# A change to a kernel

A Trainium2 kernel in raw Bass. Each change is traced through the code before it is run; then its result is given, and at the end why.

## The inputs

From the reference program:

~~~python
kernel_name = 'mk_xattn_ffn_d2_seqx_r8_496b78'
~~~

The reference program's inputs, by name, type and shape:

~~~text
x: float32 [64, 64, 256]
ctx_2048: float32 [64, 64, 256]
mask_BxS2_ik0: int32 [64, 64]
L0_xattn_W_q: float32 [64, 512]
L0_xattn_W_kv: float32 [64, 1024]
L0_xattn_W_out: float32 [512, 64]
L0_xattn_b_out: float32 [64]
L0_ffn_gate_w: float32 [16, 256]
L0_ffn_w1: float32 [16, 64, 256]
L0_ffn_w2: float32 [16, 256, 64]
L0_ffn_w3: float32 [16, 64, 256]
L0_ffn_ws_gate: float32 [256, 256]
L0_ffn_ws_up: float32 [256, 256]
L0_ffn_ws_down: float32 [256, 256]
L0_ffn_shared_gate_w: float32 [1, 256]
L1_xattn_Wq: float32 [256, 256]
L1_xattn_bq: float32 [256]
L1_xattn_Wk: float32 [256, 256]
L1_xattn_bk: float32 [256]
L1_xattn_Wv: float32 [256, 256]
L1_xattn_bv: float32 [256]
L1_xattn_Wo: float32 [256, 256]
L1_xattn_bo: float32 [256]
L1_xattn_ln_gamma: float32 [256]
L1_xattn_ln_beta: float32 [256]
L1_xattn_residual_scale: float32 []
L1_ffn_gate_w: float32 [32, 256]
L1_ffn_gate_b: float32 [32]
L1_ffn_w_gate: float32 [32, 256, 128]
L1_ffn_b_gate: float32 [32, 128]
L1_ffn_w_up: float32 [32, 256, 128]
L1_ffn_b_up: float32 [32, 128]
L1_ffn_w_down: float32 [32, 128, 256]
L1_ffn_b_down: float32 [32, 256]
~~~

## The kernel

This version passes the check below. Parts that the changes do not touch are left out, as marked.

~~~python
import concourse.bass as bass
from concourse import mybir
from contextlib import ExitStack
F32 = mybir.dt.float32
BF16 = mybir.dt.bfloat16
I32 = mybir.dt.int32
ALU = mybir.AluOpType
ACT = mybir.ActivationFunctionType
AX = mybir.AxisListType
P = 128
B, S, H = 64, 64, 256
T = B * S
NT = T // P
KT = H // P
EPS = 1e-5
A_HEADS = 8
# ... lines 17 to 38 stand in the diff
    def __call__(self, name, shape, dt=F32):
        words = 1
        for n in shape[1:]:
            words *= n
        first = self.used
        self.used += words
        view = self.whole[0:shape[0], first:first + words]
        if dt != F32:
            view = view.bitcast(dt)
        if len(shape) == 2:
            return view
        dims = dict(zip("abcdef", shape[1:]))
        return view.rearrange(f"p ({' '.join(dims)}) -> p {' '.join(dims)}", **dims)
class Stages:
    def __init__(self, ctx, nc, name, words):
        self.ctx, self.nc = ctx, nc
        self.semaphores = []
        ctx.callback(self.clear)
        self.arena = ctx.enter_context(nc.sbuf_tensor(f"{name}_arena", [P, words], F32))
        self.banks = ctx.enter_context(nc.psum_tensor(f"{name}_banks", [P, 8, 512], F32))
    def clear(self):
        self.nc.clear_and_free_semaphores(self.semaphores)
        self.nc.all_engine_barrier()
    def retire(self, count):
        self.nc.clear_and_free_semaphores(self.semaphores[:count])
        del self.semaphores[:count]
class Stage:
    def __init__(self, stages, name, arena=None):
        self.stages, self.nc, self.name = stages, stages.nc, name
        self.arena = stages.arena if arena is None else arena
        self.used = [0]
    def part(self, name):
        part = Stage(self.stages, name, self.arena)
        part.used = self.used
        return part
    def sbuf(self, name, shape, dt=F32):
        if dt != F32:
            return self.stages.ctx.enter_context(self.nc.sbuf_tensor(f"{self.name}_{name}", shape, dt))
        words = 1
        for n in shape[1:]:
            words *= n
        first = self.used[0]
        self.used[0] += words
        view = self.arena[0:shape[0], first:first + words]
        if len(shape) == 2:
            return view
        dims = dict(zip("abcdef", shape[1:]))
        return view.rearrange(f"p ({' '.join(dims)}) -> p {' '.join(dims)}", **dims)
    def bank(self, first, count=1):
        return self.stages.banks[:, first, :] if count == 1 else self.stages.banks[:, first:first + count, :]
    def sem(self, name):
# ... lines 90 to 139 stand in the diff
    ph = Stage(stages, "attn0")
    ph.used[0] = first
    x_sb, a_dup, b_dup, ctx_d, ident = sb["x"], sb["a_dup"], sb["b_dup"], sb["ctx_d"], sb["ident"]
    xn = ph.sbuf("xn", [P, 2, A_N])
    total = ph.sbuf("row_sum", [P, 1])
# ... lines 145 to 160 left out
    loaded = [ph.sem("tile_loaded0"), ph.sem("tile_loaded1")]
# ... lines 162 to 172 left out
    def done(eng, s, it, per, index):
        if isinstance(it, int):
            if it * per + index >= 0:
                eng.wait_ge(s, it * per + index + 1)
        else:
            eng.wait_ge(s, it * per + (index + 1))
# ... lines 179 to 184 left out
    def tile_loaded(eng, it, t):
        eng.wait_ge(loaded[t % 2], 32 * (t // 2 + 1))
    def rows_loaded(eng, t):
        eng.wait_ge(x_loaded[t % 3], 16 * (t // 3 + 1))
# ... lines 189 to 194 left out
    def _(sp):
        def load(it, t):
            tile = it * 2 + t
            for c in range(2):
                sp.dma_start(ctx_d[c * S:(c + 1) * S, t % 2, :, :],
                             ins["ctx"][bass.ds(tile * 2, 2), :, :].rearrange("b s n -> s b n"))\
                  .then_inc(loaded[t % 2], 16)
        def load_rows(t):
            sp.dma_start(x_sb[:, bass.ds(t, 1), :].rearrange("p a n -> p (a n)"),
# ... lines 204 to 212 stand in the diff
            step_done(sp, s_made, 0, 2 * TILE * t + 2 * TILE - 1)
            load(0, t + 2)
            if t + 3 < NT:
                load_rows(t + 3)
    @block.tensor
    def _(pe):
        def queries_values(it, p):
            t, c = p // TILE, p % TILE
            kt, part = c % KT, c // KT
# ... lines 222 to 233 stand in the diff
                                        b_dup[half, part * A_N:(part + 1) * A_N], start=True, stop=True)
            last.then_inc(qv_made, 1)
        def scores(it, n):
            p, b = n // 2, n % 2
            pair_done(pe, q_ready, it, p)
            step_done(pe, exp_ready, it, n - 2)
            for qt in range(2):
                for h in range(2):
                    half = slice(h * S, (h + 1) * S)
                    last = nc.tensor.matmul(ps_s[:, b, 2 * h + qt, :], q_sb[half, p % 2, b, qt * P:(qt + 1) * P],
                                            ctx_d[half, p // TILE % 2, b, :], start=True, stop=True)
            last.then_inc(s_made, 1)
        def transposes(it, n):
# ... lines 247 to 252 stand in the diff
                        half = slice(d * S, (d + 1) * S)
                        last = nc.tensor.transpose(ps_t[:, d, kt, c * S:(c + 1) * S],
                                                   prob[half, n % 4, c, kt * P:(kt + 1) * P], ident[half, half])
            last.then_inc(t_made, 1)
        def outputs(it, p):
# ... lines 258 to 262 left out
            for h in range(2):
                head = p % TILE * 2 + h
                for kt in range(KT):
                    for b in range(2):
                        last = nc.tensor.matmul(ps_qo[b * S:(b + 1) * S, 0, 0:A_N],
                                                vb[:, p // TILE % 2, kt, b, head * S:(head + 1) * S],
                                                prob_t[:, p % 2, b, kt, 2 * h:2 * h + 2, :],
                                                start=(h == 0 and kt == 0), stop=(h == 1 and kt == KT - 1))
            last.then_inc(o_made, 1)
        def period(it, r):
            if exists(it, r + 1):
# ... lines 274 to 279 stand in the diff
                transposes(it, 2 * r)
            if exists(it, r - 1):
                outputs(it, r - 1)
            if exists(it, r):
# ... lines 284 to 286 left out
    def _(act):
# ... lines 288 to 291 left out
        def copy_values(it, v):
            t, c = v // TILE, v % TILE
            kt, part = c % KT, c // KT
# ... lines 295 to 310 left out
        def norm_apply(it, t):
# ... lines 312 to 314 left out
            nc.scalar.activation(xn[:, t % 2, :], tile, ACT.Identity, bias=shift[:, 0:1], scale=rstd[:, 0:1])\
                .then_inc(xn_ready, 1)
        def exps(it, n):
            step_done(act, max_ready, it, n)
            step_done(act, t_made, it, n - 4)
            step_done(act, rsum_ready, it, n - 2)
            for c in range(4):
# ... lines 322 to 327 stand in the diff
                copy_values(it, r + 2)
            if r % TILE == 1 and exists(it, r + TILE - 1):
                norm_apply(it, r // TILE + 1)
            for b in range(2):
# ... lines 332 to 340 left out
    def _(dve):
# ... lines 342 to 349 left out
        def copy_transposed(it, n):
            step_done(dve, t_made, it, n)
            pair_done(dve, o_made, it, n // 2 - 2)
            nc.vector.tensor_copy(prob_t[:, n // 2 % 2, n % 2, :, :, :].rearrange("p k c (d s) -> p d (k c) s", d=2),
                                  ps_t[:, :, :, :].rearrange("p d k (c s) -> p d (k c) s", s=S)).then_inc(t_ready, 1)
        def residual(it, p):
            tile = x_sb[:, bass.ds(it * 2 + p // TILE, 1), :].rearrange("p a n -> p (a n)")
# ... lines 357 to 362 stand in the diff
                nc.vector.tensor_tensor(tile, ps_qo[:, 0, 0:A_N], tile, ALU.add).then_inc(x_ready, 1)
        def period(it, r):
            if exists(it, r + 1):
                maxima(it, 2 * r + 2)
# ... lines 367 to 370 left out
                reciprocals(it, 2 * r + 2)
            if exists(it, r - 1) and r < TOTAL:
                residual(it, r - 1)
            if exists(it, r):
# ... lines 375 to 380 stand in the diff
    def _(pool):
        def normalise(it, n):
            step_done(pool, rsum_ready, it, n)
            nc.gpsimd.tensor_tensor(prob[:, n % 4, :, :], prob[:, n % 4, :, :],
                                    rsum[:, n % 2, :].unsqueeze(2).to_broadcast([P, 4, A_N]),
                                    ALU.mult).then_inc(prob_ready, 1)
        def mean(it, t):
            tile_done(pool, total_ready, it, t)
            tile_done(pool, shift_ready, it, t - 1)
            nc.gpsimd.tensor_tensor(negmean[:, :], total[:, :], over_n[:, 0:1], ALU.mult).then_inc(mean_ready, 1)
        def inverse_deviation(it, t):
            tile_done(pool, squares_ready, it, t)
            tile_done(pool, rstd_ready, it, t - 1)
# ... lines 394 to 399 stand in the diff
            tile_done(pool, rstd_ready, it, t)
            nc.gpsimd.tensor_tensor(shift[:, :], negmean[:, :], rstd[:, :], ALU.mult).then_inc(shift_ready, 1)
# ... lines 402 to 407 stand in the diff
                mean(it, r // TILE + 2)
            if r % TILE == 0 and exists(it, r + TILE):
                inverse_deviation(it, r // TILE + 1)
                mean_shift(it, r // TILE + 1)
# ... lines 412 to 414 left out
    def finished(eng):
        pair_done(eng, x_ready, 0, TOTAL - 1)
    return ending[0], finished
# ... lines 418 to 423 left out
class Moe:
    def __init__(self, nc, name, experts, top, inner):
        self.name, self.E, self.K, self.I = name, experts, top, inner
        self.CAP = T + P
        self.NB = (T * top + experts * (P - 1)) // P + 1
        self.NB += -self.NB % 8
        self.spare = self.NB - T * top // P
        assert self.spare * P <= self.CAP
        rows = experts * self.CAP + self.spare * P
        self.rows_in = nc.dram_tensor(name + "_rows_in", (rows, RW), F32, kind="Internal").ap()
        self.by_token = nc.dram_tensor(name + "_by_token", (DUMP + P, H), F32, kind="Internal").ap()
    def tables(self, ctx, nc, views=None):
        def sbt(name, shape, dt):
            if views is not None and dt != BF16:
                return views(name, shape, dt)
            return ctx.enter_context(nc.sbuf_tensor(self.name + name, shape, dt))
        E, K = self.E, self.K
        self.place = sbt("_place", [P, NG, K, GT], I32)
        self.weight = sbt("_weight", [P, NG, K, GT], F32)
        self.chosen = sbt("_chosen", [P, NT, K], F32)
        self.iota = sbt("_iota", [P, GT * K, E], F32)
        self.region = sbt("_region", [P, GT, E], F32)
        self.total = sbt("_total", [P, E], BF16)
        self.block_expert = sbt("_block_expert", [1, self.NB], I32)
        self.block_row = sbt("_block_row", [1, self.NB], I32)
        self.pad_row = sbt("_pad_row", [1, E], I32)
def zero_operands(ph, block, nc, sb, w_down0, inner):
    zeroed = ph.sem("operands_zeroed")
    @block.vector
    def _(dve):
# ... lines 454 to 467 stand in the diff
        nc.gpsimd.memset(sb["zeros"][:, :], 0.0).then_inc(made, 1)
        nc.gpsimd.iota(sb["block_iota"][:, :], pattern=[[1, 256]], base=0, channel_multiplier=0,
                       allow_small_or_imprecise_dtypes=True).then_inc(made, 1)
        pool.wait_ge(made, 5)
        nc.gpsimd.affine_select(out=sb["before"][:, :], in_=sb["before"][:, :], compare_op=ALU.is_gt, fill=0.0,
                                base=0, pattern=[[1, P]], channel_multiplier=-1).then_inc(made, 1)
        nc.gpsimd.affine_select(out=sb["upto"][:, :], in_=sb["upto"][:, :], compare_op=ALU.is_ge, fill=0.0,
                                base=0, pattern=[[1, P]], channel_multiplier=-1).then_inc(made, 1)
        for m in moes:
            nc.gpsimd.iota(m.iota[:, :, :], pattern=[[0, GT * m.K], [1, m.E]], base=0, channel_multiplier=0,
                           allow_small_or_imprecise_dtypes=True).then_inc(made, 1)
            nc.gpsimd.iota(m.region[:, :, :], pattern=[[0, GT], [m.CAP, m.E]], base=0, channel_multiplier=0,
                           allow_small_or_imprecise_dtypes=True).then_inc(made, 1)
            nc.gpsimd.iota(m.place[:, :, :, :], pattern=[[GT * P * m.K, NG], [1, m.K], [P * m.K, GT]], base=0,
                           channel_multiplier=m.K).then_inc(made, 1)
            nc.gpsimd.memset(m.total[:, :], 0.0).then_inc(made, 1)
# ... lines 484 to 496 stand in the diff
class Tables:
    def __init__(self, ph, m, bias):
        E, NB = m.E, m.NB
        self.bias = bias
        self.first = ph.sbuf("first_blocks", [E, NB])
        self.of_block = ph.sbuf("expert_of_block", [E, NB])
        self.bias_made = ph.sem("block_bias_made")
        self.count = ph.sbuf("count", [E, 4])
        self.count_i = ph.sbuf("count_i", [E, 1], I32)
        self.blocks = ph.sbuf("blocks", [E, 1])
        self.below = ph.sbuf("below", [E, NB])
        self.row = ph.sbuf("row", [1, 3, NB])
        self.pe_done = ph.sem("tables_products")
        self.dve_done = ph.sem("tables_steps")
        self.tables_ready = ph.sem("tables_ready")
        self.padded = [ph.sem("padding_written0"), ph.sem("padding_written1")]
class Entered:
    def __init__(self, m, tb, later_written, later_count):
        self.m, self.tb, self.later_written, self.later_count = m, tb, later_written, later_count
    def tables(self, eng):
        eng.wait_ge(self.tb.dve_done, 9 if self.tb.bias is None else 12)
    def __call__(self, pool):
        self.tables(pool)
        if self.tb.bias is not None:
            pool.wait_ge(self.tb.bias_made, 2)
        for padding_written in self.tb.padded:
            pool.wait_ge(padding_written, 16 * (self.m.E // 2))
        pool.wait_ge(self.later_written, self.later_count)
def table_products(nc, sb, m, tb, ps):
    E, NB = m.E, m.NB
    def counts(pe):
        nc.tensor.matmul(ps[0][0:E, 0:1], m.total[:, :], sb["ones"][:, 0:1], start=True, stop=True)
        nc.tensor.matmul(ps[1][0:1, 0:E], sb["ones"][:, 0:1], m.total[:, :], start=True, stop=True).then_inc(tb.pe_done, 1)
    def ends(pe):
        pe.wait_ge(tb.dve_done, 4)
        nc.tensor.matmul(ps[2][0:E, 0:1], sb["upto"][0:E, 0:E], tb.blocks[:, :], start=True, stop=True).then_inc(tb.pe_done, 1)
    def blocks_below(pe):
        pe.wait_ge(tb.dve_done, 5)
        nc.tensor.matmul(ps[3][0:1, 0:NB], sb["onesf"][0:E, 0:1], tb.below[:, :], start=True, stop=True)
        nc.tensor.matmul(ps[3][0:1, 256:256 + NB], tb.blocks[:, :], tb.below[:, :], start=True, stop=True).then_inc(tb.pe_done, 1)
    return counts, ends, blocks_below
def table_steps(nc, sb, m, tb, ps):
    E, NB = m.E, m.NB
    count, count_i, blocks, below, row = tb.count, tb.count_i, tb.blocks, tb.below, tb.row
    pe_done, dve_done, tables_ready = tb.pe_done, tb.dve_done, tb.tables_ready
    def sizes(dve):
        dve.wait_ge(pe_done, 1)
        nc.vector.tensor_scalar(count[:, 0:1], ps[0][0:E, 0:1], float(P - 1), None, ALU.add).then_inc(dve_done, 1)
        nc.vector.tensor_tensor(m.pad_row[:, :], ps[1][0:1, 0:E], m.region[0:1, 0, :], ALU.add).then_inc(tables_ready, 1)
# ... lines 546 to 551 left out
    def blocks_before(dve):
        dve.wait_ge(pe_done, 2)
        nc.vector.tensor_copy(count[:, 1:2], ps[2][0:E, 0:1]).then_inc(tables_ready, 1)
        dve.wait_ge(tables_ready, 2)
        nc.vector.tensor_scalar(below[:, :], sb["block_iota"][0:E, 0:NB], count[:, 1:2], None, ALU.is_ge).then_inc(dve_done, 1)
    def rows(dve):
        dve.wait_ge(pe_done, 3)
        nc.vector.tensor_scalar(m.block_expert[:, :], ps[3][0:1, 0:NB], float(E - 1), None, ALU.min).then_inc(dve_done, 1)
        nc.vector.tensor_scalar(row[:, 0, :], ps[3][0:1, 0:NB], float(m.CAP), None, ALU.mult).then_inc(dve_done, 1)
        nc.vector.tensor_tensor(row[:, 1, :], sb["block_iota"][0:1, 0:NB], ps[3][0:1, 256:256 + NB], ALU.subtract).then_inc(dve_done, 1)
# ... lines 562 to 577 left out
    def _(act):
        pad(act, mybir.EngineType.Activation, 1)
    @block.sync
    def _(sp):
        pad(sp, mybir.EngineType.SP, 0)
        for s in tb.padded:
            sp.wait_ge(s, 16 * (E // 2))
def block_tables(block, nc, sb, m, tb, ps, counts_final):
    E, NB = m.E, m.NB
# ... lines 587 to 591 left out
    def _(pe):
        counts_final(pe)
        counts(pe)
        ends(pe)
        blocks_below(pe)
        if tb.bias is not None:
            pe.wait_ge(dve_done, 12)
            for u in range(2):
                last = nc.tensor.matmul(ps[0][0:m.I, u * 256:u * 256 + NB], tb.bias[:, u, :], tb.of_block[:, :], start=True, stop=True)
            last.then_inc(tb.bias_made, 1)
    @block.vector
    def _(dve):
        sizes(dve)
        blocks_before(dve)
        rows(dve)
        if tb.bias is not None:
            nc.vector.tensor_tensor(count[:, 2:3], count[:, 1:2], blocks[:, :], ALU.subtract).then_inc(dve_done, 1)
            dve.wait_ge(dve_done, 10)
            nc.vector.tensor_scalar(tb.first[:, :], sb["block_iota"][0:E, 0:NB], count[:, 2:3], None, ALU.is_ge).then_inc(dve_done, 1)
            dve.wait_ge(dve_done, 11)
            nc.vector.tensor_tensor(tb.of_block[:, :], tb.first[:, :], below[:, :], ALU.subtract).then_inc(dve_done, 1)
            dve.wait_ge(tb.bias_made, 1)
            nc.vector.tensor_copy(m.block_bias[:, :, :], ps[0][0:m.I, :].rearrange("p (u n) -> p u n", u=2)[:, :, 0:NB])\
                .then_inc(tb.bias_made, 1)
            dve.wait_ge(tb.bias_made, 2)
    table_pads(block, nc, sb, m, tb)
ALPHA, LIMIT = 1.702, 7.0
def experts(stages, block, nc, sb, m, w_gu, w_down, bias, entered):
    NB, I = m.NB, m.I
    HALVES = P // I
    BODY, RING, OUTS, TAILS = 6, 4, 8, 16
    ph = Stage(stages, f"{m.name}_experts")
# ... lines 624 to 626 left out
    gate = ph.sbuf("gate", [P, 2, 2 // HALVES, P])
# ... lines 628 to 655 left out
    def half(b):
# ... lines 657 to 659 left out
    def block_experts(engine_type):
        loaded = {}
        def of_pair(it, r):
            first = r // 2 * 2
# ... lines 664 to 670 left out
    def _(sp):
        top = m.E * m.CAP + (m.spare - 1) * P
        entered.tables(sp)
        def load(r):
            _, at = nc.values_load_multi_w_load_instructions(
                m.block_row[0:1, 2 * r:2 * r + 2], (mybir.EngineType.SP,), min_val=0,
                max_val=top, skip_runtime_bounds_check_because="block_tables makes rows of whole blocks")
            if r == 0:
                sp.wait_ge(opened, 1)
            if r >= BODY:
                sp.wait_ge(tails_kept, r - BODY + 1)
            for b in range(2):
                sp.dma_start(rows[:, r % BODY, b, :], m.rows_in[bass.ds(at[b], P), :]).then_inc(rows_loaded[r % BODY], 16)
        for r in range(NP):
            load(r)
# ... lines 686 to 804 left out
    def _(pool):
        for s in dict.fromkeys((x_made, x_ready, w_ready, gu_made, gate_ready, gu_used, function_ready, a_ready, y_made, y_ready)):
            pool.sem_inc(s, LD)
        entered(pool)
        pool.sem_inc(opened, 1)
        def store(it, r):
            done(pool, y_ready, it, r)
            pool.sem_inc(passed, 1)
            for b in range(2):
                place = dest[:, r % TAILS, b:b + 1].bitcast(I32)
                pool.indirect_dma_start(m.by_token, bass.IndirectOffsetOnAxis(ap=place, axis=0),
                                        outs[:, r % OUTS, b, :], None, bounds_check=T * m.K - 1, oob_is_err=False)\
                    .then_inc(rows_stored[r % OUTS], 16)
        for r in range(NP):
            store(0, r)
# ... lines 820 to 823 left out
class Routing:
    def __init__(self, ph, nc, sb, m, wg, bias):
        ph = ph.part(f"{m.name}_routing")
        E, K = m.E, m.K
        self.nc, self.sb, self.m, self.wg, self.bias = nc, sb, m, wg, bias
# ... lines 829 to 834 left out
        self.mask = ph.sbuf("mask", [P, GT, E], BF16)
# ... lines 836 to 840 left out
        self.ps = ph.bank(7)
# ... lines 842 to 848 left out
        self.steps = ph.sem("routing_steps")
# ... lines 850 to 868 left out
    def choose(self, dve, it, q, done):
        nc, m, K, E = self.nc, self.m, self.m.K, self.m.E
        done(dve, self.logits_made, it, q)
        ps = self.ps[:, 0:GT * self.W].rearrange("p (j e) -> p j e", j=GT)
# ... lines 873 to 921 left out
        nc, sb, m, E = self.nc, self.sb, self.m, self.m.E
# ... lines 923 to 925 left out
            nc.tensor.matmul(out, sb["before"][:, :], self.mask[:, j, :], start=True, stop=False)
# ... lines 927 to 931 left out
        nc, m, K, E = self.nc, self.m, self.m.K, self.m.E
# ... lines 933 to 980 left out
def shared_expert(stages, block, nc, sb, m, w, last_residual, finished, retired, later, later_written, written_before):
    ph = Stage(stages, "shared")
    DEPTH = 4
# ... lines 984 to 1018 left out
    def _(sp):
        sp.wait_ge(opened, 1)
        sp.wait_ge(later_written, written_before)
        for into, source in later:
            sp.dma_start(into, source).then_inc(later_written, 16)
# ... lines 1024 to 1194 left out
def norm_statistics(nc, dve, x_sb, it, q, stats, mv, vare, norm_steps, passed):
    base = it * 6 + 3 * q
    for j in range(GT):
        last = nc.vector.bn_stats(stats[:, j, :], x_sb[:, bass.ds((it * 2 + q) * GT + j, 1), :].rearrange("p a n -> p (a n)"))
# ... lines 1199 to 1202 left out
        last = nc.vector.bn_aggr(mv[:, j, :], stats[:, j, :])
# ... lines 1204 to 1209 left out
    nc.gpsimd.tensor_tensor(rstd[:, :], vare[:, :], sb["minus_half"][:, 0:1].to_broadcast([P, GT]), ALU.pow)\
# ... lines 1211 to 1215 left out
        last = nc.vector.tensor_scalar(xn[:, j, 0:H],
                                       x_sb[:, bass.ds((it * 2 + q) * GT + j, 1), :].rearrange("p a n -> p (a n)"),
                                       mv[:, j, 0:1], rstd[:, j:j + 1], ALU.subtract, ALU.mult)
    last.then_inc(xn_ready, 1)
C_HEADS = 16
C_DH = H // C_HEADS
C_HALF = C_HEADS // KT
VW = C_DH + 1
def attention1(stages, block, nc, ins, sb, before, before_stored, retired, m, w, region, later, later_written, written_before):
    ph = Stage(stages, "attn1")
    x_sb, ident = sb["x"], sb["ident"]
# ... lines 1227 to 1235 left out
    first = ph.used[0]
# ... lines 1237 to 1262 left out
    loaded = [ph.sem("ct_loaded0"), ph.sem("ct_loaded1")]
# ... lines 1264 to 1281 left out
    BODY = 2 * GT
# ... lines 1283 to 1437 left out
    def _(act):
# ... lines 1439 to 1458 left out
        def copy_values(it, r, u):
            use_done(act, bank_made, it, u)
            tdone(act, pv_made, it, r - 4)
            for b in range(2):
                half = slice(b * S, (b + 1) * S)
# ... lines 1464 to 1523 left out
    def _(dve):
# ... lines 1525 to 1547 left out
        def normalise(it, r):
            tdone(dve, pv_made, it, r)
            ps = ps_pv[:, 0:C_HALF * 2 * VW].rearrange("p (h b v) -> p h b v", h=C_HALF, b=2)
# ... lines 1551 to 1557 left out
        def delta_statistics(it, r):
            base = it * (3 * BODY) + 3 * r
# ... lines 1560 to 1569 left out
            nc.vector.tensor_scalar(vare_d[:, r % 2:r % 2 + 1], mv_d[:, r % 2, 1:2], w["rs"][:, 1:2], EPS,
                                    ALU.mult, ALU.add).then_inc(steps_d, 1)
# ... lines 1572 to 1624 left out
    def _(pool):
# ... lines 1626 to 1652 left out
            nc.gpsimd.tensor_tensor(rstd_d[:, r % 2:r % 2 + 1], vare_d[:, r % 2:r % 2 + 1], sb["minus_half"][:, :],
                                    ALU.pow).then_inc(rstd_d_ready, 1)
# ... lines 1655 to 1677 left out
        for r in range(FIRST + len(rounds)):
            step(0, r)
            for t in range((r + 3) * GT, min((r + 4) * GT, NT)):
                add_parts(t)
            if (r + 4) * GT == NT:
                pool.wait_ge(added_by_pool, NT - BY_DVE)
                rt.clear_tails(pool, xf)
        for q in range(NG - Routing.RING, NG):
            rt.mark_sent(pool, 0, q)
    def counts_final(pe):
        gdone(pe, rt.slots_ready, NG // 2 - 1, 1)
        gdone(pe, xft_ready, NG // 2 - 1, 1)
# ... lines 1690 to 1717 stand in the diff
        nc.vector.tensor_scalar(w["rs"][:, 0:1], rs[:, :], 0.0, 0.3, ALU.max, ALU.min).then_inc(steps, 1)
        nc.vector.tensor_copy(sb["masks"][:, :, 0], mask_i[:, :]).then_inc(masked, 1)
        dve.wait_ge(masked, 1)
        nc.vector.tensor_scalar(sb["masks"][:, :, 0], sb["masks"][:, :, 0], 0.5, None, ALU.is_gt).then_inc(masked, 1)
        dve.wait_ge(steps, 3)
        nc.vector.tensor_tensor(w["rs"][:, 1:2], w["rs"][:, 0:1], w["rs"][:, 0:1], ALU.mult).then_inc(steps, 1)
        nc.vector.tensor_scalar(w["gamma"][:, :], w["gamma"][:, :], w["rs"][:, 0:1], None, ALU.mult).then_inc(steps, 1)
        dve.wait_ge(masked, 2)
        nc.vector.tensor_scalar(sb["masks"][:, :, 1], sb["masks"][:, :, 0], 50.0, -50.0, ALU.mult, ALU.add)\
            .then_inc(masked, 1)
        dve.wait_ge(steps, 5)
# ... lines 1729 to 1746 stand in the diff
                                base=0, pattern=[[-C_DH, C_HALF]], channel_multiplier=1).then_inc(made, 1)
        pool.wait_ge(made, 2)
        nc.gpsimd.affine_select(out=head_mask[:, :], in_=head_mask[:, :], compare_op=ALU.is_gt, fill=0.0,
                                base=C_DH, pattern=[[C_DH, C_HALF]], channel_multiplier=-1).then_inc(made, 1)
        pool.wait_ge(made, 3)
        nc.gpsimd.tensor_tensor(w["strip_mask"][:, :], head_mask[:, 0:4], head_mask[:, 4:8], ALU.add).then_inc(made, 1)
        pool.wait_ge(made, 4)
def combine1(stages, block, nc, sb, m, out, region, all_stored):
    K, E, DEPTH = m.K, m.E, 8
    ph = Stage(stages, "combine1", region)
    got = ph.sbuf("rows_got", [P, DEPTH, K, H])
# ... lines 1758 to 1768 left out
    loaded = [ph.sem(f"rows_loaded{n}") for n in range(DEPTH)]
    paired, used = ph.sem("pairs_summed"), ph.sem("sums_used")
    stored = ph.sem("tiles_stored")
    @block.sync
    def _(sp):
        all_stored(sp)
        for t in range(NT):
            if t >= DEPTH:
                sp.wait_ge(paired, t - DEPTH + 1)
            sp.dma_start(got[:, t % DEPTH, :, :], m.by_token[t * P * K:(t + 1) * P * K, :].rearrange("(p k) h -> p k h", k=K))\
              .then_inc(loaded[t % DEPTH], 16)
    @block.tensor
    def _(pe):
# ... lines 1782 to 1787 left out
                last = nc.tensor.transpose(ps_t[0:E, j, :], by_expert[:, g % 2, j, :], sb["ident"][:, :])
            last.then_inc(we_t_made, 1)
        def sum_tile(t):
            pe.wait_ge(paired, t + 1)
            pe.wait_ge(we_t_ready, t // GT + 1)
            if t >= BANKS:
                pe.wait_ge(used, t - BANKS + 1)
            for c in range(2):
                nc.tensor.matmul(ps_sum[:, t % BANKS, 0:H], sb["ident"][:, :], pairs[:, t % RING, c, :],
                                 start=(c == 0), stop=False)
# ... lines 1798 to 1805 left out
    def _(act):
        act.wait_ge(cleared, 1)
        for g in range(NG):
            act.wait_ge(we_t_made, g + 1)
            if g > 1:
                act.wait_ge(summed, GT * (g - 1))
            nc.scalar.activation(by_expert_t[0:E, g % 2, :, :], ps_t[0:E, :, :], ACT.Copy).then_inc(we_t_ready, 1)
    @block.vector
    def _(dve):
        def expert_weights(g):
# ... lines 1816 to 1819 left out
            nc.vector.tensor_tensor(weighted[:, :, :, :], onehot[:, :, :, :],
                                    m.weight[:, g, :, :].rearrange("p k j -> p j k").unsqueeze(3)
                                    .to_broadcast([P, GT, K, E]), ALU.mult).then_inc(expert_steps, 1)
# ... lines 1823 to 1827 left out
        def add_pairs(t):
            dve.wait_ge(loaded[t % DEPTH], 16 * (t // DEPTH + 1))
# ... lines 1830 to 1833 left out
        def add_sum(t):
            dve.wait_ge(summed, t + 1)
            nc.vector.tensor_tensor(sb["x"][:, t, :], ps_sum[:, t % BANKS, 0:H], sb["x"][:, t, :], ALU.add).then_inc(used, 1)
# ... lines 1837 to 1846 left out
        dve.wait_ge(used, NT)
    @block.gpsimd
    def _(pool):
        for t in range(NT):
            pool.wait_ge(used, t + 1)
            pool.dma_start(out[t * P:(t + 1) * P, :], sb["x"][:, t, :]).then_inc(stored, 16)
        pool.wait_ge(stored, 16 * NT)
def build_program(nc, ins, out):
    with ExitStack() as ctx:
        def sbt(name, shape, dt=F32):
            return ctx.enter_context(nc.sbuf_tensor(name, shape, dt))
        m0 = Moe(nc, "l0", experts=16, top=2, inner=64)
        m1 = Moe(nc, "l1", experts=32, top=4, inner=128)
        sb = dict(x=sbt("x_sb", [P, NT, H]), ident=sbt("ident", [P, P]), minus_half=sbt("minus_half", [P, 1]),
                  onesf=sbt("onesf", [P, 1]), ones=sbt("ones", [P, P], BF16), before=sbt("before", [P, P], BF16),
                  upto=sbt("upto", [P, P]), zeros=sbt("zeros", [P, RW]), block_iota=sbt("block_iota", [P, 256]),
                  masks=sbt("masks", [P, NT, 2]), bias1=sbt("bias1", [m1.E, 2, m1.I]), b_down=sbt("b_down_sb", [P, H]),
                  b_out=sbt("b_out", [P, 1]))
        m1.tables(ctx, nc)
        m1.block_bias = sbt("l1_block_bias", [m1.I, 2, m1.NB])
        w1 = dict(gate=sbt("w1_gate", [P, KT, m1.E]), gate_b=sbt("w1_gate_b", [P, m1.E]),
# ... lines 1868 to 1871 left out
        w_down1 = sbt("w_down1", [P, m1.E, H])
        later_loaded = ctx.enter_context(nc.semaphore("later_loaded"))
        weights = sbt("weights", [P, m1.E * KT * 2 * m1.I])
        w_gu1 = weights[:, :].rearrange("p (e k n) -> p e k n", e=m1.E, k=KT)
        first = Views(weights)
        w_gu0 = first("w_gu0", [P, m0.E, KT, 2 * m0.I])
        w_down0 = first("w_down0", [P, 2, m0.E, H])
        w0 = dict(gate=first("w0_gate", [P, KT, m0.E + 1]), shared_in=first("w0_shared_in", [P, 2, KT, H]),
                  shared_out=first("w0_shared_out", [P, 2, H]))
        m0.tables(ctx, nc, first)
        assert first.used <= m1.E * KT * 2 * m1.I
        later = [(w0["gate"][:, :, :], ins["w0_gate"]), (w0["shared_in"][:, :, :, :], ins["shared_in"]),
                 (w0["shared_out"][:, :, :], ins["shared_out"]), (w_gu0[:, :, :, :], ins["w_gu0"]),
                 (w_down0[0:m0.I, 0, :, :], ins["w_down0"]), (w_down0[m0.I:P, 1, :, :], ins["w_down0"])]
        stages = Stages(ctx, nc, "layers", 13950)
        kept = Views(stages.arena)
# ... lines 1888 to 1909 stand in the diff
            first_stored = experts(stages, block, nc, sb, m0, w_gu0, w_down0, None, entered)
            entered = attention1(stages, block, nc, ins, sb, m0, first_stored, retired, m1, w1, w_gu1, pieces, later_loaded, written + 16)
            all_stored = experts(stages, block, nc, sb, m1, w_gu1, w_down1, m1.block_bias, entered)
            combine1(stages, block, nc, sb, m1, out, weights, all_stored)
# ... lines 1914 to 1945 left out
def kernel(**inputs):
# ... lines 1947 to 1950 left out
    arrays, ins = {}, {}
    for name, a in _layouts({n: np.asarray(a) for n, a in inputs.items()}).items():
        arrays["in_" + name] = np.ascontiguousarray(a)
        ins[name] = nc.dram_tensor("in_" + name, a.shape, mybir.dt.from_np(a.dtype), kind="ExternalInput").ap()
# ... lines 1955 to 1958 left out
~~~

## The check

Each version is built for the chip and then run in the instruction-level simulator with its race detector on. The run must end, and the outputs must be finite and agree with the reference within bounds. A version can fail by a data race, a semaphore race, a deadlock, NaN or inf, wrong values, a read of memory that it has not written, or a refusal by the build. The simulator fills memory that was never written with NaN and refuses most reads of bytes that still belong to an earlier tile. The race detector takes semaphore waits and drains, with what follows from them, as order. Queue order serves between TensorE's matmuls and transposes, except in the row-tile case below; on another engine it does not order a compute instruction's write after an earlier compute instruction's read, whatever the distance. It also counts as data races, when nothing orders them, two engines on one PSUM bank and 32-partition quadrant, reads included; two matmuls from different row tiles of one tiling mode into one bank and quadrant; and two Pool instructions in which different Q7 cores both read or both write the same 16 partitions, the cores being counted from each operand's start partition. A wait on an engine's compute instruction covers its earlier compute instructions. Most reads of SBUF or PSUM bytes last written under another tensor's name are refused, padding included.

## Change 1, to the kernel above

~~~diff
--- before.py
+++ after.py
@@ -17,22 +17,6 @@
 A_DH = 64
 A_N = H
 LEAD = 2
-class Phase:
-    def __init__(self, ctx, nc, name, views, banks):
-        self.ctx, self.nc, self.name = ctx, nc, name
-        self.views, self.banks = views, banks
-        self.semaphores = []
-        ctx.callback(self.clear)
-    def clear(self):
-        if self.semaphores:
-            self.nc.clear_and_free_semaphores(self.semaphores)
-            self.nc.all_engine_barrier()
-    def sbuf(self, name, shape, dt=F32):
-        return self.views(name, shape, dt)
-    def sem(self, name):
-        semaphore = self.nc.alloc_semaphore(f"{self.name}_{name}")
-        self.semaphores.append(semaphore)
-        return semaphore
 class Views:
     def __init__(self, whole):
         self.whole, self.used = whole, 0
@@ -90,50 +74,55 @@
         semaphore = self.nc.alloc_semaphore(f"{self.name}_{name}")
         self.stages.semaphores.append(semaphore)
         return semaphore
-def setup_attention_weights(ph, block, nc, ins, sb):
-    wq = ph.sbuf("wq_dup", [A_DH, A_HEADS, 2, S])
-    wk = ph.sbuf("wk_h", [A_DH, A_HEADS, S])
-    wv = ph.sbuf("wv_dup", [A_DH, A_HEADS, 2, S])
-    wo = ph.sbuf("wo_h", [A_DH, A_HEADS, S])
-    ps = ph.banks
-    weights_in = ph.sem("weights_in")
-    zeroed = ph.sem("zeroed")
-    folded = ph.sem("products")
-    copied = ph.sem("copied")
+class Fold:
+    def __init__(self, ph):
+        self.wq = ph.sbuf("wq_h", [A_DH, A_HEADS, S])
+        self.wk = ph.sbuf("wk_h", [A_DH, A_HEADS, S])
+        self.wv = ph.sbuf("wv_h", [A_DH, A_HEADS, S])
+        self.wo = ph.sbuf("wo_h", [A_DH, A_HEADS, S])
+        self.ps = ph.bank(0, 2)
+        self.queries_in, self.values_in = ph.sem("query_weights_in"), ph.sem("value_weights_in")
+        self.b_out_in = ph.sem("b_out_in")
+        self.ident_made = ph.sem("ident_made")
+        self.folded = ph.sem("products")
+        self.copied = ph.sem("copied")
+def setup_attention_weights(fold, block, nc, ins, sb):
+    wq, wk, wv, wo, ps = fold.wq, fold.wk, fold.wv, fold.wo, fold.ps
     @block.sync
     def _(sp):
-        for c in range(2):
-            sp.dma_start(wq[:, :, c, :], ins["wq"]).then_inc(weights_in, 16)
-            sp.dma_start(wv[:, :, c, :], ins["wv"]).then_inc(weights_in, 16)
-            sp.dma_start(sb["b_out"][c * S:(c + 1) * S, :], ins["b_out"]).then_inc(weights_in, 16)
-        sp.dma_start(wk[:, :, :], ins["wk"]).then_inc(weights_in, 16)
-        sp.dma_start(wo[:, :, :], ins["wo"]).then_inc(weights_in, 16)
+        sp.dma_start(wq[:, :, :], ins["wq"]).then_inc(fold.queries_in, 16)
+        sp.dma_start(wk[:, :, :], ins["wk"]).then_inc(fold.queries_in, 16)
+        sp.dma_start(wv[:, :, :], ins["wv"]).then_inc(fold.values_in, 16)
+        sp.dma_start(wo[:, :, :], ins["wo"]).then_inc(fold.values_in, 16)
     @block.gpsimd
     def _(pool):
-        pool.memset(sb["minus_half"][:, :], -0.5)
-        pool.memset(sb["onesf"][:, :], 1.0)
-        pool.memset(sb["ident"][:, :], 0.0).then_inc(zeroed, 1)
-        pool.wait_ge(zeroed, 1)
+        pool.memset(sb["minus_half"][:, :], -0.5).then_inc(fold.ident_made, 1)
+        pool.memset(sb["onesf"][:, :], 1.0).then_inc(fold.ident_made, 1)
+        pool.memset(sb["ident"][:, :], 0.0).then_inc(fold.ident_made, 1)
+        pool.wait_ge(fold.ident_made, 3)
         pool.affine_select(out=sb["ident"][:, :], in_=sb["ident"][:, :], compare_op=ALU.not_equal, fill=1.0,
-                           base=0, pattern=[[-1, P]], channel_multiplier=1).then_inc(zeroed, 1)
+                           base=0, pattern=[[-1, P]], channel_multiplier=1).then_inc(fold.ident_made, 1)
     @block.tensor
     def _(pe):
-        pe.wait_ge(weights_in, 16 * 8)
+        pe.wait_ge(fold.queries_in, 32)
         for h in range(A_HEADS):
-            nc.tensor.matmul(ps[:, 0, h * S:(h + 1) * S], wq[:, h, :, :].rearrange("d c s -> d (c s)"),
-                             wk[:, h, :], start=True, stop=True)
+            last = nc.tensor.matmul(ps[:, 0, h * S:(h + 1) * S],
+                                    wq[:, h, :].unsqueeze(1).to_broadcast([A_DH, 2, S]),
+                                    wk[:, h, :], start=True, stop=True)
+        last.then_inc(fold.folded, 1)
+        pe.wait_ge(fold.values_in, 32)
         for h in range(A_HEADS):
-            last = nc.tensor.matmul(ps[:, 1, h * S:(h + 1) * S], wv[:, h, :, :].rearrange("d c s -> d (c s)"),
+            last = nc.tensor.matmul(ps[:, 1, h * S:(h + 1) * S],
+                                    wv[:, h, :].unsqueeze(1).to_broadcast([A_DH, 2, S]),
                                     wo[:, h, :], start=True, stop=True)
-        last.then_inc(folded, 1)
+        last.then_inc(fold.folded, 1)
     @block.vector
     def _(dve):
-        dve.wait_ge(folded, 1)
-        nc.vector.tensor_scalar(sb["a_dup"][:, :], ps[:, 0, :], float(A_DH) ** -0.5, None, ALU.mult).then_inc(copied, 1)
-        nc.vector.tensor_copy(sb["b_dup"][:, :], ps[:, 1, :]).then_inc(copied, 1)
-        dve.wait_ge(copied, 2)
-        dve.wait_ge(weights_in, 16 * 8)
-def attention0(stages, block, first, nc, ins, sb, scratch, later=(), later_written=None):
+        dve.wait_ge(fold.folded, 1)
+        nc.vector.tensor_scalar(sb["a_dup"][:, :], ps[:, 0, :], float(A_DH) ** -0.5, None, ALU.mult).then_inc(fold.copied, 1)
+        dve.wait_ge(fold.folded, 2)
+        nc.vector.tensor_copy(sb["b_dup"][:, :], ps[:, 1, :]).then_inc(fold.copied, 1)
+def attention0(stages, block, first, nc, ins, sb, scratch, fold, setup1, constants, later=(), later_written=None):
     TILE = 4
     TOTAL = NT * TILE
     BODY = 2 * TILE
@@ -204,9 +193,12 @@
                          ins["x"][bass.ds(t * P, P), :]).then_inc(x_loaded[t % 3], 16)
         load_rows(0)
         load(0, 0)
+        for half in range(2):
+            sp.dma_start(sb["b_out"][half * S:(half + 1) * S, :], ins["b_out"]).then_inc(fold.b_out_in, 16)
         load_rows(1)
         load(0, 1)
         load_rows(2)
+        constants.loads(sp)
         for into, source in later:
             sp.dma_start(into, source).then_inc(later_written, 16)
         for t in range(NT - 2):
@@ -222,12 +214,16 @@
             if c == 0:
                 tile_done(pe, xn_ready, it, t)
                 tile_loaded(pe, it, t)
+            if p == 0:
+                pe.wait_ge(fold.copied, 1)
             pair_done(pe, v_ready, it, p - 1)
             pair_done(pe, x_ready, it, p - 4)
             for b in range(2):
                 half = slice(b * S, (b + 1) * S)
                 nc.tensor.matmul(ps_qo[:, b, A_N:2 * A_N], a_dup[half, c * P:(c + 1) * P],
                                  xn[half, t % 2, :], start=True, stop=True)
+            if p == 0:
+                pe.wait_ge(fold.copied, 2)
             for b in range(2):
                 half = slice(b * S, (b + 1) * S)
                 last = nc.tensor.matmul(ps_qo[:, b, 0:A_N], ctx_d[half, t % 2, b, kt * P:(kt + 1) * P],
@@ -247,6 +243,9 @@
             step_done(pe, prob_ready, it, n)
             step_done(pe, t_ready, it, n - 1)
             pe.sem_inc(passed, 1)
+            if n == 0:
+                pe.wait_ge(fold.ident_made, 4)
+                setup1.bias_used(pe)
             for c in range(4):
                 for kt in range(KT):
                     for d in range(2):
@@ -274,6 +273,8 @@
                 scores(it, 2 * r + 2)
             if exists(it, r + 2):
                 queries_values(it, r + 2)
+            if r == -2:
+                setup1.bias_product(pe)
             if exists(it, r + 1):
                 scores(it, 2 * r + 3)
             if exists(it, r):
@@ -322,6 +323,7 @@
                 last = nc.scalar.activation(prob[:, n % 4, c, :], ps_s[:, n % 2, c, :], ACT.Exp,
                                             bias=negmax[:, n % 2, c:c + 1], accum_out=sums[:, n % 2, c:c + 1])
             last.then_inc(exp_ready, 1)
+        setup1.loads(act)
         def period(it, r):
             if exists(it, r + 2):
                 copy_queries(it, r + 2)
@@ -357,6 +359,7 @@
             pair_done(dve, o_made, it, p)
             pair_done(dve, x_ready, it, p - 1)
             if p % TILE == TILE - 1:
+                dve.wait_ge(fold.b_out_in, 32)
                 nc.vector.scalar_tensor_tensor(out=tile, in0=ps_qo[:, 0, 0:A_N], scalar=sb["b_out"][:, 0:1], in1=tile,
                                                op0=ALU.add, op1=ALU.add).then_inc(x_ready, 1)
             else:
@@ -375,6 +378,8 @@
                 copy_transposed(it, 2 * r + 1)
             if exists(it, r + 1):
                 reciprocals(it, 2 * r + 3)
+        setup1.steps_of(dve)
+        constants.bias(dve)
         run(dve, period)
         ending.append(lambda: residual(0, TOTAL - 1))
     @block.gpsimd
@@ -394,6 +399,7 @@
             nc.gpsimd.tensor_scalar(vare[:, :], squares[:, :], 1.0 / A_N, EPS, ALU.mult, ALU.add).then_inc(vare_ready, 1)
             tile_done(pool, vare_ready, it, t)
             tile_done(pool, xn_ready, it, t - 1)
+            pool.wait_ge(fold.ident_made, 4)
             nc.gpsimd.tensor_tensor(rstd[:, :], vare[:, :], sb["minus_half"][:, :], ALU.pow)\
                 .then_inc(rstd_ready, 1)
         def mean_shift(it, t):
@@ -402,6 +408,9 @@
         nc.gpsimd.memset(over_n[:, :], -1.0 / A_N).then_inc(over_n_set, 1)
         pool.wait_ge(over_n_set, 1)
         def period(it, r):
+            if r == -1:
+                setup1.masks_of(pool)
+                constants.tables(pool)
             if exists(it, r + 1):
                 normalise(it, 2 * r + 2)
             if r % TILE == 3 and exists(it, r + TILE + 1):
@@ -454,14 +463,15 @@
         nc.vector.memset(sb["b_down"][:, :], 0.0).then_inc(zeroed, 1)
         nc.vector.memset(w_down0[inner:P, 0, :, :], 0.0).then_inc(zeroed, 1)
         nc.vector.memset(w_down0[0:inner, 1, :, :], 0.0).then_inc(zeroed, 1)
-        dve.wait_ge(zeroed, 3)
     return zeroed
-def setup_constants(ph, block, nc, ins, sb, moes, zeroed):
-    m0, m1 = moes
-    made = ph.sem("constants_made")
-    bias_in, bias_raised = ph.sem("bias_loaded"), ph.sem("bias_raised")
-    @block.gpsimd
-    def _(pool):
+class Constants:
+    def __init__(self, ph, nc, ins, sb, moes, zeroed):
+        self.nc, self.ins, self.sb, self.moes, self.zeroed = nc, ins, sb, moes, zeroed
+        self.made = ph.sem("constants_made")
+        self.zeros_made = ph.sem("zeros_made")
+        self.bias_in, self.bias_raised = ph.sem("bias_loaded"), ph.sem("bias_raised")
+    def tables(self, pool):
+        nc, sb, moes, made = self.nc, self.sb, self.moes, self.made
         nc.gpsimd.memset(sb["ones"][:, :], 1.0).then_inc(made, 1)
         nc.gpsimd.memset(sb["before"][:, :], 1.0).then_inc(made, 1)
         nc.gpsimd.memset(sb["upto"][:, :], 1.0).then_inc(made, 1)
@@ -484,13 +494,12 @@
         nc.gpsimd.iota(sb["zeros"][:, DEST:DEST + 1].bitcast(I32), pattern=[[0, 1]], base=DUMP,
                        channel_multiplier=1).then_inc(made, 1)
         pool.wait_ge(made, 8 + 4 * len(moes))
-    @block.vector
-    def _(dve):
+    def bias(self, dve):
+        nc, sb, bias_in, bias_raised = self.nc, self.sb, self.bias_in, self.bias_raised
         dve.wait_ge(bias_in, 32)
         nc.vector.tensor_scalar(sb["bias1"][:, 1, :], sb["bias1"][:, 1, :], 1.0, None, ALU.add).then_inc(bias_raised, 1)
-        dve.wait_ge(bias_raised, 1)
-    @block.sync
-    def _(sp):
+    def loads(self, sp):
+        ins, sb, m1, bias_in, zeroed = self.ins, self.sb, self.moes[1], self.bias_in, self.zeroed
         sp.dma_start(sb["bias1"][:, :, :], ins["bias_gu1"].rearrange("e (u n) -> e u n", u=2)).then_inc(bias_in, 16)
         sp.wait_ge(zeroed, 1)
         sp.dma_start(sb["b_down"][0:m1.E, :], ins["b_down1"]).then_inc(bias_in, 16)
@@ -1690,28 +1699,31 @@
         tdone(pe, clip_ready, NG // 2 - 1, BODY - 1)
     block_tables(block, nc, sb, m, tb, [ps_x[:, 0, :], ps_x[:, 1, :], ps_s[:, 0, :], ps_s[:, 1, :]], counts_final)
     return Entered(m, tb, later_written, written_before + 16 * len(later))
-def setup_attention1(ph, block, nc, ins, sb, w):
-    mask_i = ph.sbuf("mask_i", [P, NT], I32)
-    rs = ph.sbuf("rs_in", [P, 1])
-    bv = ph.sbuf("bv_in", [P, KT])
-    bv_wide = ph.sbuf("bv_wide", [P, KT, P])
-    ps_b = ph.banks[:, 0, :]
-    bias_made = ph.sem("bias_made")
-    loaded, steps, masked = ph.sem("weights_loaded"), ph.sem("scale_steps"), ph.sem("mask_steps")
-    names = ("q", "k", "v", "o", "gate")
-    @block.sync
-    def _(sp):
-        for n in names:
-            sp.dma_start(w[n][:, :, :], ins["w_" + n]).then_inc(loaded, 16)
+class SetupAttention1:
+    def __init__(self, ph, nc, ins, sb, w):
+        self.nc, self.ins, self.sb, self.w = nc, ins, sb, w
+        self.mask_i = ph.sbuf("mask_i", [P, NT], I32)
+        self.rs = ph.sbuf("rs_in", [P, 1])
+        self.bv = ph.sbuf("bv_in", [P, KT])
+        self.bv_wide = ph.sbuf("bv_wide", [P, KT, P])
+        self.ps_b = ph.bank(5)
+        self.bias_made = ph.sem("bias_made")
+        self.loaded, self.steps, self.masked = ph.sem("weights_loaded"), ph.sem("scale_steps"), ph.sem("mask_steps")
+        self.made = ph.sem("head_mask_made")
+    def loads(self, act):
+        ins, sb, w, loaded = self.ins, self.sb, self.w, self.loaded
+        for n in ("q", "k", "v", "o", "gate"):
+            act.dma_start(w[n][:, :, :], ins["w_" + n]).then_inc(loaded, 16)
         for n in ("bq", "bk"):
-            sp.dma_start(w[n][:, :], ins[n]).then_inc(loaded, 16)
-        sp.dma_start(bv[:, :], ins["bv"]).then_inc(loaded, 16)
+            act.dma_start(w[n][:, :], ins[n]).then_inc(loaded, 16)
+        act.dma_start(self.bv[:, :], ins["bv"]).then_inc(loaded, 16)
         for n in ("bo", "beta", "gamma", "gate_b"):
-            sp.dma_start(w[n][:, :], ins[n].broadcast_to([P, w[n].shape[1]])).then_inc(loaded, 16)
-        sp.dma_start(rs[:, :], ins["rs"].broadcast_to([P, 1])).then_inc(loaded, 16)
-        sp.dma_start(mask_i[:, :], ins["mask"]).then_inc(loaded, 16)
-    @block.vector
-    def _(dve):
+            act.dma_start(w[n][:, :], ins[n].broadcast_to([P, w[n].shape[1]])).then_inc(loaded, 16)
+        act.dma_start(self.rs[:, :], ins["rs"].broadcast_to([P, 1])).then_inc(loaded, 16)
+        act.dma_start(self.mask_i[:, :], ins["mask"]).then_inc(loaded, 16)
+    def steps_of(self, dve):
+        nc, sb, w, loaded, steps, masked = self.nc, self.sb, self.w, self.loaded, self.steps, self.masked
+        bv, bv_wide, rs, mask_i, ps_b, bias_made = self.bv, self.bv_wide, self.rs, self.mask_i, self.ps_b, self.bias_made
         dve.wait_ge(loaded, 16 * 14)
         nc.vector.tensor_copy(bv_wide[:, :, :], bv[:, :].unsqueeze(2).to_broadcast([P, KT, P])).then_inc(steps, 1)
         nc.vector.tensor_scalar(w["bq"][:, :], w["bq"][:, :], C_DH ** -0.5, None, ALU.mult).then_inc(steps, 1)
@@ -1729,18 +1741,19 @@
         dve.wait_ge(masked, 3)
         dve.wait_ge(bias_made, 1)
         nc.vector.tensor_tensor(w["bo"][:, :], ps_b[:, 0:H], w["bo"][:, :], ALU.add).then_inc(steps, 1)
-        dve.wait_ge(steps, 6)
-    @block.tensor
-    def _(pe):
+    def bias_product(self, pe):
+        nc, w, loaded, steps, ps_b, bv_wide, bias_made = (self.nc, self.w, self.loaded, self.steps, self.ps_b, self.bv_wide,
+                                                          self.bias_made)
         pe.wait_ge(loaded, 16 * 14)
         pe.wait_ge(steps, 1)
         for kt in range(KT):
             last = nc.tensor.matmul(ps_b[:, 0:H], bv_wide[:, kt, :], w["o"][:, kt, :], start=(kt == 0), stop=(kt == KT - 1))
         last.then_inc(bias_made, 1)
-    @block.gpsimd
-    def _(pool):
+    def bias_used(self, pe):
+        pe.wait_ge(self.steps, 6)
+    def masks_of(self, pool):
+        nc, w, made = self.nc, self.w, self.made
         head_mask = w["head_mask"]
-        made = ph.sem("head_mask_made")
         nc.gpsimd.memset(head_mask[:, :], 1.0).then_inc(made, 1)
         pool.wait_ge(made, 1)
         nc.gpsimd.affine_select(out=head_mask[:, :], in_=head_mask[:, :], compare_op=ALU.is_ge, fill=0.0,
@@ -1888,22 +1901,21 @@
         kept.used = 5600
         sb.update(a_dup=kept("a_dup", [P, A_HEADS * S]), b_dup=kept("b_dup", [P, A_HEADS * S]),
                   ctx_d=kept("ctx_d", [P, 2, 2, A_N]))
-        with ExitStack() as setup:
-            temporary = Views(stages.arena)
-            phases = [Phase(setup, nc, name, temporary, stages.banks[:, 2 * n:2 * n + 2, :])
-                      for n, name in enumerate(("fold", "setup1", "constants"))]
-            block = setup.enter_context(nc.Block())
-            zeroed = zero_operands(phases[0], block, nc, sb, w_down0, m0.I)
-            setup_attention_weights(phases[0], block, nc, ins, sb)
-            setup_attention1(phases[1], block, nc, ins, sb, w1)
-            setup_constants(phases[2], block, nc, ins, sb, (m0, m1), zeroed)
         later += [(m.rows_in[m.E * m.CAP:m.E * m.CAP + m.spare * P, :].rearrange("(c p) h -> p c h", p=P),
                    sb["zeros"][:, :].unsqueeze(1).to_broadcast([P, m.spare, RW])) for m in (m0, m1)]
         written = 16 * len(later)
         part = 2
         pieces = [(w_gu1[:, c:c + part, :, :], ins["w_gu1"][:, c:c + part, :, :]) for c in range(0, m1.E, part)]
         with nc.Block() as block:
-            last_residual, finished = attention0(stages, block, kept.used, nc, ins, sb, w_down1, later, later_loaded)
+            temporary = Stage(stages, "setup")
+            fold = Fold(temporary.part("fold"))
+            setup1 = SetupAttention1(temporary.part("setup1"), nc, ins, sb, w1)
+            zeroed = zero_operands(temporary, block, nc, sb, w_down0, m0.I)
+            constants = Constants(temporary.part("constants"), nc, ins, sb, (m0, m1), zeroed)
+            assert temporary.used[0] <= 5600
+            setup_attention_weights(fold, block, nc, ins, sb)
+            last_residual, finished = attention0(stages, block, kept.used, nc, ins, sb, w_down1, fold, setup1, constants, later,
+                                                 later_loaded)
             attention_semaphores = len(stages.semaphores)
             entered = shared_expert(stages, block, nc, sb, m0, w0, last_residual, finished, attention_semaphores, ((w_down1[:, :, :], ins["w_down1"]),), later_loaded, written)
             retired = len(stages.semaphores)
~~~

### Trace

1. Hunks, in order.
- `Phase` is deleted.
- `Fold` replaces the body setup of `setup_attention_weights`: the four weights sit un-duplicated in the arena, `ps` is banks 0 and 1, and beside `folded` and `copied` there are new semaphores `queries_in`, `values_in`, `b_out_in`, `ident_made`.
- `attention0` on SP: `b_out` loads, then `constants.loads(sp)` before the `later` loop.
- `attention0` on PE: waits on `fold.copied`, `ident_made` and `bias_used`, with `bias_product` at r == -2.
- `attention0` on ACT: `setup1.loads(act)`.
- `attention0` on DVE: a `b_out_in` wait, then `steps_of` and `bias` ahead of `run`.
- `attention0` on Pool: an `ident_made` wait, and `masks_of` plus `tables` at r == -1.
- `zero_operands` loses a final wait.
- `Constants` replaces `setup_constants`; it adds `zeros_made`.
- `SetupAttention1` replaces `setup_attention1`, with `ps_b` in bank 5 and loads moved to ACT.
- `build_program`: the separate setup block is gone; setup shares a block with `attention0`.

2. What does the removed block take away? `with ExitStack() as setup:` closed a `Block` and ran `Phase.clear`, whose `all_engine_barrier()` stood between every setup write and every `attention0` read. Each setup product therefore needs a wait that covers it now. The products are `a_dup`, `b_dup`, `ident`, `minus_half`, `onesf`, `b_out`, the `w1` tensors, `masks`, `ones`, `before`, `upto`, `zeros`, `block_iota`, the iota tables, each Moe's `total`, `bias1`, `b_down` and the zeroed parts of `w_down0`.

3. Fold weights. `queries_in` receives wq and wk, 32; `values_in` receives wv and wo, 32. PE waits 32 for each, so the full DMA completions are covered. The stationary operand `wq[:, h, :].unsqueeze(1).to_broadcast([A_DH, 2, S])` is 64 partitions with free pattern step 0 count 2, then 64: 128 columns, partition taken from dim 0 alone. Output is [128, 64] per head, 8 heads fill 512 fp32, one bank. DVE reads bank 0 after `folded` 1 while PE writes bank 1: different banks. Legal on the printed lines.

4. `a_dup` and `b_dup`. PE waits `copied` 1 before the first `a_dup` matmul and `copied` 2 before the first `b_dup` matmul, at p == 0; later pairs follow in PE order. Could the p == 0 write to `ps_qo` meet DVE still reading bank 1? Which banks `ps_qo` holds is in omitted lines, so nothing can be concluded.

5. `ident` and neighbours. `ident_made` rises 1, 2, 3 by the memsets, 4 by `affine_select`, which waits for 3. PE waits 4 at n == 0 before the first transpose; Pool waits 4 before `minus_half` in `pow`. These are closed by `pe.wait_ge(fold.ident_made, 4)` and its Pool twin.

6. `b_out`. Two loads of 16 give 32, and DVE waits `fold.b_out_in, 32` before the residual that uses `sb["b_out"]`. Covered.

7. Can the setup chain deadlock? DVE order is zero memsets, fold copies, `steps_of`, `bias`, then `run`. `steps_of` waits `loaded` 16 * 14: 5 + 2 + 1 + 4 + 1 + 1 = 14 DMAs on ACT, issued before ACT's periods. It then waits `bias_made` 1, given by PE at r == -2 after `queries_values(it, 0)`. That call waits `xn_ready` for tile 0, made by ACT's `norm_apply`, and `copied` 2, made by DVE before `steps_of`. `bias_product` waits `steps` 1, the first DVE step. Then DVE's `bias` waits `bias_in` 32 from SP, which waits only `zeroed` 1, an early DVE memset. No cycle shows, although who makes `total` and `squares` is in left-out lines.

8. Setup1 counts. `steps` ends at 6: `bv_wide`, `bq`, `rs`, `rs` squared, gamma, `bo`; PE's `bias_used` waits 6 before the first transpose, and DVE itself passed through `bias_made`. Bank 5 is read by DVE before that point, so a later use of bank 5 by transposes would be ordered; other uses of bank 5 sit in omitted lines.

9. Constants on Pool. `made` counts ones, before, upto, zeros, block_iota = 5, two selects = 7, 4 per Moe = 15, last iota into the DEST column of `zeros` = 16. The final wait is 8 + 4 * 2 = 16. Pool is content. All this runs when Pool's `period` reaches r == -1, after the first tile's mean and deviation steps for tile 0, so not at the start.

10. Who reads `zeros`, and with what wait? `later` gains, for m in (m0, m1), a DMA into `m.rows_in[...]` from `sb["zeros"][:, :].unsqueeze(1).to_broadcast([P, m.spare, RW])`. On SP the sequence is `load_rows(0)`, `load(0, 0)`, two `b_out` loads, `load_rows(1)`, `load(0, 1)`, `load_rows(2)`, `constants.loads(sp)`, then `for into, source in later: sp.dma_start(...)`. Is `loads` the place of the wait? It holds a `bias1` DMA, `sp.wait_ge(zeroed, 1)`, and the `b_down` DMA, and the class `Tables` follows. `zeroed` is incremented by DVE memsets of `b_down` and `w_down0`; it says nothing of Pool.

11. The candidate cover is `zeros_made`. It is allocated in `Constants.__init__`, yet the `zeros` memset still ends `.then_inc(made, 1)`, the DEST iota ends `.then_inc(made, 1)`, and no SP line waits on `made` or `zeros_made`. Only the removed barrier ordered these accesses. So the Pool memset and iota that write `sb["zeros"]` are unordered with SP's two DMAs that read it. No other SP wait comes earlier: the first per-step wait, on `s_made`, stands after the `later` loop. Issue order on SP says nothing of Pool, and the Trainium skill's DMA page gives completion semaphores as the ordering an author has.

12. Is it only a possible overlap? SP reaches the loop after one short wait, whereas Pool reaches r == -1 after loading tile 0 and several cross-engine steps. The read may even come before the write. That is a read of unwritten bytes too, but the pair of accesses is unordered on every schedule.

13. Remaining places. The `w_down0` DMAs write `[0:m0.I, 0]` and `[m0.I:P, 1]`, disjoint from the memset halves `[inner:P, 0]` and `[0:inner, 1]`. The `b_down` DMA waits `zeroed` 1, the first memset. Arena use: fold 4 * 512 = 2048 words, setup1 F32 about 259, far under 5600. The iota tables and `bias1` are read much later, through unseen chains.

14. Ranking. The `zeros` read without a wait is certain and is met early, in SP's `later` loop. A race is the expected report; a complaint of unwritten memory at the same DMA is second. The possible `ps_qo` bank meeting with bank 1 is third and rests on unseen lines; it too would be a race. The forecast is that the version fails by a data race on `sb["zeros"]`.

Verdict before the run: it fails with a data race (chance of passing: 5 in 100).

### Result

The version was refused by the build.

~~~text
AssertionError: matmul: the stationary operand (lhsT) lowers to [[13950, 64], [0, 2], [1, 64]], which must be a [K, M] pattern with exactly one free dimension (got 3 dims including the partition dim); slice or rearrange lhsT so its free dims merge (the compiler back end: "RHS AP can only have one free dimension")
  line 1968, in kernel: build_program(nc, ins, out)
  line 1916, in build_program: setup_attention_weights(fold, block, nc, ins, sb)
  line 105, in setup_attention_weights: @block.tensor
  line 109, in _: last = nc.tensor.matmul(ps[:, 0, h * S:(h + 1) * S],
~~~

## Trying a fix

The build refuses the first `wq` product. `wq[:, h, :].unsqueeze(1).to_broadcast([A_DH, 2, S])` lowers to `[[13950, 64], [0, 2], [1, 64]]`: a partition dim, then a step of 0 and a step of 1, which cannot merge into the one free dimension that lhsT may have. The removed weights held two real copies, so their `c s` merged. The `wv` product has the same slip. A repair must still fill both 64-partition halves of `ps`. One matmul per half, with the plain `wq[:, h, :]` or `wv[:, h, :]`, does so and keeps the change's single loads and smaller buffers; doubled buffers would undo that. Step 11 names a second fault, hidden by this refusal: the `later` DMAs read `sb["zeros"]` unordered after Pool's writes. SP has to wait for all 16 counts of `constants.made`.

~~~diff
--- before.py
+++ after.py
@@ -107,13 +107,13 @@
         pe.wait_ge(fold.queries_in, 32)
         for h in range(A_HEADS):
-            last = nc.tensor.matmul(ps[:, 0, h * S:(h + 1) * S],
-                                    wq[:, h, :].unsqueeze(1).to_broadcast([A_DH, 2, S]),
-                                    wk[:, h, :], start=True, stop=True)
+            for c in range(2):
+                last = nc.tensor.matmul(ps[c * S:(c + 1) * S, 0, h * S:(h + 1) * S], wq[:, h, :],
+                                        wk[:, h, :], start=True, stop=True)
         last.then_inc(fold.folded, 1)
         pe.wait_ge(fold.values_in, 32)
         for h in range(A_HEADS):
-            last = nc.tensor.matmul(ps[:, 1, h * S:(h + 1) * S],
-                                    wv[:, h, :].unsqueeze(1).to_broadcast([A_DH, 2, S]),
-                                    wo[:, h, :], start=True, stop=True)
+            for c in range(2):
+                last = nc.tensor.matmul(ps[c * S:(c + 1) * S, 1, h * S:(h + 1) * S], wv[:, h, :],
+                                        wo[:, h, :], start=True, stop=True)
         last.then_inc(fold.folded, 1)
     @block.vector
@@ -200,4 +200,5 @@
         load_rows(2)
         constants.loads(sp)
+        sp.wait_ge(constants.made, 8 + 4 * len(constants.moes))
         for into, source in later:
             sp.dma_start(into, source).then_inc(later_written, 16)
~~~

Each stationary operand now has one free dimension, and the two halves differ only in the column tile, so both keep row tile 0 and each product is written once. The SP wait orders the memset and the DEST iota before the `later` reads. Pool reaches r == -1 with tile 0 alone, which SP has already loaded, so no cycle is expected. The main risk left is a fold bank shared with `ps_qo`, or another lost barrier in left-out lines. Chance of passing: 73 in 100.

The patched version passed the check.

The run confirms that one matmul per 64-partition half is accepted and gives right values; the patched version was not run on a chip. This cures the refusal, for 32 fold matmuls in place of 16. No run tested the SP wait alone, so that half is not proven. It holds the `later` loads back until Pool has made all its constants; `zeros_made`, incremented after the DEST iota, could carry the same order. The forecast's start-up order rests partly on left-out lines.

## Why change 1 failed

The rule comes from the message: the stationary operand may have one free dimension only. Two free dims, each with a count above 1, merge into one only if the outer step equals the inner step times the inner count, here 1 * 64; the broadcast's outer step of 0 does not. Before the change the duplicate existed in memory, so its outer step was 64. For `zeros`, the rule is that SP's reads need a wait on Pool's writes; the removed barrier gave that order.

On a chip. The build refuses this version, so no program exists and nothing reaches a chip.

The trace in hindsight. Step 3 went wrong. It wrote out the deciding operand, "free pattern step 0 count 2, then 64: 128 columns", and closed with "Legal on the printed lines". It took a product of 128 columns and the partition-from-dim-0 rule as enough. The removed `rearrange("d c s -> d (c s)")` of a duplicated tile was the printed hint that one merged dim had been wanted; the requirement itself is only in the message.

Steps 10 and 11 found a second fault: SP reads `sb["zeros"]` in the `later` loop with no wait on Pool, and `zeros_made` is never used. The refusal stops before that could show, and the patched version has the missing wait, so no run showed the race. Step 14 ranked that race first, though a refusal precedes any simulation.

To carry over. When a change gives a matmul a new view as its stationary operand, such as a step-0 broadcast, write out its lowered dims and check that the free ones merge into one; do this before looking for races, since a refusal comes first.
